# A change to a kernel

A Trainium2 kernel in Tile for eight cores. Each change is traced through the code before it is run; then its result is given, and at the end why.

## The inputs

From the reference program:

~~~python
kernel_name = 'mk_audio_tower_d1_tok_audfeat1024_r4_880198'
~~~

The reference program's inputs, by name, type and shape, before any split over the cores:

~~~text
x: bfloat16 [8, 750, 256]
L0_tok_conv_w: bfloat16 [256, 256, 2]
L0_tok_conv_b: bfloat16 [256]
L0_tok_ln_gamma: bfloat16 [256]
L0_tok_ln_beta: bfloat16 [256]
L0_attn_W_qkv: bfloat16 [256, 3072]
L0_attn_W_out: bfloat16 [1024, 256]
L0_ffn_router_w: bfloat16 [256, 8]
L0_ffn_router_b: bfloat16 [8]
L0_ffn_w1: bfloat16 [8, 256, 2048]
L0_ffn_b1: bfloat16 [8, 2048]
L0_ffn_w2: bfloat16 [8, 1024, 256]
L0_ffn_b2: bfloat16 [8, 256]
~~~

## The kernel

This version passes the check below.

~~~python
from contextlib import ExitStack
import concourse.bass as bass
from concourse import mybir
from concourse.libnrt import PhysicalAddress, get_dma_mask_from_physical, logical_to_physical_core_id
BF = mybir.dt.bfloat16
F32 = mybir.dt.float32
F16 = mybir.dt.float16
I32 = mybir.dt.int32
ALU = mybir.AluOpType
ACT = mybir.ActivationFunctionType
EngineType = mybir.EngineType
AX = mybir.AxisListType
P = 125
NT = 3
T = 375
NE = 8
CAP = 128
EPS = 1e-5
WORST = CAP
BASE = (0, T - 2 * CAP, T - CAP)
LAST = (NE - 3, NE - 2, NE - 1)
ROW = 512
OFF = [0, 0, 375]
def input_shard_spec():
    return {"x": (("core_a", "core_b", "hbm"), None, None)}
def kernel(tc, ins, outs):
    nc = tc.nc
    out = outs[0]
    x = ins["x"]
    with (
        tc.sbuf_pool(name="const", bufs=1) as cp,
        tc.sbuf_pool(name="work", bufs=2) as wp,
        tc.psum_pool(name="psm", bufs=4) as pm,
    ):
        es = ExitStack()
        pb = es.enter_context(tc.psum_pool(name="psb", bufs=2))
        ap_ = es.enter_context(tc.sbuf_pool(name="early", bufs=1))
        def mm_tile(shape, dtype=F32):
            return pm.tile(shape, dtype, name="mm", tag="mm")
        onesf = cp.tile([128, 128], BF, name="onesf")
        nc.vector.memset(onesf[:], 1.0)
        ident = cp.tile([128, 128], BF, name="ident")
        nc.gpsimd.affine_select(
            out=ident[:], in_=onesf[:], pattern=[[-1, 128]], compare_op=ALU.is_equal, fill=0.0, base=0,
            channel_multiplier=1,
        )
        half = cp.tile([128, 128], BF, name="half")
        nc.vector.tensor_scalar(out=half[:], in0=ident[:], scalar1=0.5, scalar2=None, op0=ALU.mult)
        neghalf = cp.tile([128, 1], F32, name="neghalf")
        nc.vector.memset(neghalf[:], -0.5)
        wsrc = cp.tile([128, 512], BF, name="wsrc")
        nc.vector.memset(wsrc[:], 0.0)
        def keep_warm(n, cols=512):
            for _ in range(n):
                w = pm.tile([128, 512], F32, name="mm", tag="mm")
                nc.tensor.matmul(w[:, 0:cols], lhsT=wsrc[:, 0:128], rhs=wsrc[:, 0:cols], start=True, stop=True)
        warm_act = cp.tile([1, 1], F32, name="warm_act")
        nc.vector.memset(warm_act[:], 0.0)
        nc.scalar.activation(out=warm_act[:], in_=warm_act[:], func=ACT.Exp)
        rows = cp.tile([128, 768], BF, name="rows")
        nc.vector.memset(rows[:], 0.0)
        xv = x[0, :, :].flatten().rearrange("(c p f) -> p c f", c=NT, p=P)
        x_sb = ap_.tile([P, NT, 512], BF, name="x_sb")
        cw_sb = ap_.tile([128, 2, 512], BF, name="cw_sb")
        nc.sync.dma_start(
            out=cw_sb[:],
            in_=ins["L0_tok_conv_w"][:, :, :].flatten().rearrange("(c p f) -> p c f", c=2, p=128),
        )
        nc.sync.dma_start(out=x_sb[:, 0, :], in_=xv[:, 0, :])
        nc.sync.dma_start(out=x_sb[:, 1:3, :], in_=xv[:, 1:3, :])
        nc.sync.dma_start(out=rows[0:1, 0:256], in_=ins["L0_tok_conv_b"][None, :])
        nc.sync.dma_start(out=rows[0:1, 256:512], in_=ins["L0_tok_ln_gamma"][None, :])
        nc.sync.dma_start(out=rows[0:1, 512:768], in_=ins["L0_tok_ln_beta"][None, :])
        wqkv = ap_.tile([128, 2, 3072], BF, name="wqkv")
        wqv = ins["L0_attn_W_qkv"].rearrange("(k p) f -> p k f", p=128)
        for s3 in (0, 1, 2):
            nc.sync.dma_start(out=wqkv[:, :, s3 * 1024:(s3 + 1) * 1024], in_=wqv[:, :, s3 * 1024:(s3 + 1) * 1024])
        rbp = cp.tile([128, 1, NE], BF, name="rbp")
        nc.gpsimd.memset(rbp[:], 0.0)
        nc.gpsimd.dma_start(out=rbp[0:1, 0, :], in_=ins["L0_ffn_router_b"][None, :])
        wout = cp.tile([128, 8, 256], BF, name="wout")
        nc.sync.dma_start(out=wout[:], in_=ins["L0_attn_W_out"].rearrange("(k p) f -> p k f", p=128))
        rw = cp.tile([128, 2, 8], BF, name="rw")
        nc.sync.dma_start(out=rw[:], in_=ins["L0_ffn_router_w"].rearrange("(k p) f -> p k f", p=128))
        b1s = cp.tile([128, 2048], BF, name="b1s")
        nc.gpsimd.memset(b1s[:], 0.0)
        nc.sync.dma_start(out=b1s[0:8, :], in_=ins["L0_ffn_b1"][:, :])
        b2s = cp.tile([8, 256], BF, name="b2s")
        nc.sync.dma_start(out=b2s[:], in_=ins["L0_ffn_b2"][:, :])
        w1 = cp.tile([128, NE, 2, 2048], BF, name="w1")
        w2 = cp.tile([128, NE, 8, 256], BF, name="w2")
        for e in range(NE):
            nc.sync.dma_start(
                out=w1[:, e, :, :], in_=ins["L0_ffn_w1"][e, :, :].rearrange("(k p) f -> p k f", p=128)
            )
            nc.sync.dma_start(
                out=w2[:, e, :, :], in_=ins["L0_ffn_w2"][e, :, :].rearrange("(k p) f -> p k f", p=128)
            )
        ut = cp.tile([128, 128], BF, name="ut")
        nc.gpsimd.affine_select(
            out=ut[:], in_=onesf[:], pattern=[[1, 128]], compare_op=ALU.is_gt, fill=0.0, base=0,
            channel_multiplier=-1,
        )
        iota = cp.tile([128, NE * CAP], F16, name="iota")
        nc.gpsimd.iota(iota[:], pattern=[[1, NE * CAP]], base=0, channel_multiplier=0,
                       allow_small_or_imprecise_dtypes=True)
        iem8 = cp.tile([128, NE], F32, name="iem8")
        nc.gpsimd.iota(iem8[:], pattern=[[1, NE]], base=-8, channel_multiplier=0,
                       allow_small_or_imprecise_dtypes=True)
        eoff = cp.tile([128, NT, NE], BF, name="eoff")
        nc.gpsimd.memset(eoff[:], 0.0)
        nc.gpsimd.iota(eoff[0:1, :, :], pattern=[[0, NT], [CAP, NE]], base=0, channel_multiplier=0,
                       allow_small_or_imprecise_dtypes=True)
        pidx = cp.tile([128, NT], F32, name="pidx")
        for j in range(NT):
            nc.gpsimd.iota(pidx[:, j:j + 1], pattern=[[0, 1]], base=BASE[j], channel_multiplier=1,
                           allow_small_or_imprecise_dtypes=True)
        ecap = cp.tile([128, NE], F32, name="ecap")
        nc.gpsimd.iota(ecap[:], pattern=[[CAP, NE]], base=0, channel_multiplier=0,
                       allow_small_or_imprecise_dtypes=True)
        ut8 = cp.tile([8, NE], F16, name="ut8")
        nc.gpsimd.tensor_copy(ut8[:], ut[0:8, 0:8])
        identh = cp.tile([128, 128], F16, name="identh")
        nc.gpsimd.tensor_copy(identh[:], ident[:])
        cwt = ap_.tile([128, 2, 2, 256], BF, name="cwt")
        xt = ap_.tile([128, NT, 4, P], BF, name="xt")
        def x_transpose(c):
            tp = mm_tile([128, 4, 128], BF)
            for q in range(4):
                nc.tensor.transpose(tp[:, q, 0:P], x_sb[:, c, q * 128:(q + 1) * 128], ident[0:P, 0:P])
            (nc.scalar.copy if c else nc.vector.tensor_copy)(xt[:, c, :, :], tp[:, :, 0:P])
        cbig = pb.tile([P, 2, 512], F32, name="cbig", tag="big")
        cbig2 = pb.tile([P, 2, 512], F32, name="cbig", tag="big")
        cps = [cbig[:, 0, 0:256], cbig2[:, 0, 0:256], mm_tile([P, 256])[:]]
        def conv(c):
            ps = cps[c]
            for k in range(2):
                for ih in range(2):
                    q = k * 2 + ih
                    nc.tensor.matmul(ps, lhsT=xt[:, c, q, :], rhs=cwt[:, k, ih, :], start=(q == 0), stop=False,
                                     skip_group_check=(q != 0))
                    nc.tensor.matmul(ps[:, ih * 128:(ih + 1) * 128], lhsT=xt[:, c, q, :], rhs=half[:],
                                     start=False, stop=False, skip_group_check=True)
            nc.tensor.matmul(ps, lhsT=onesf[:, 0:P], rhs=rows[:, 0:256], start=False, stop=True)
        with tc.manual_schedule(engines={EngineType.PE}):
            keep_warm(4)
            keep_warm(1, 256)
            cwv = cw_sb[:].rearrange("p c (i k) -> p c k i", k=2)
            for k in range(2):
                tp = mm_tile([128, 2, 256], BF)
                for ih in range(2):
                    for oc in range(2):
                        nc.tensor.transpose(
                            tp[:, ih, oc * 128:(oc + 1) * 128], cwv[:, oc, k, ih * 128:(ih + 1) * 128], ident[:]
                        )
                (nc.vector.tensor_copy if k else nc.scalar.copy)(cwt[:, k, :, :], tp[:])
            gb = cp.tile([128, 512], F32, name="gb")
            g_ps = mm_tile([128, 512])
            x_transpose(0)
            keep_warm(1, 256)
            x_transpose(1)
            conv(0)
            nc.tensor.matmul(g_ps[:], lhsT=onesf[:], rhs=rows[:, 256:768], start=True, stop=True)
            nc.scalar.copy(gb[:], g_ps[:])
            conv(1)
            x_transpose(2)
            conv(2)
            keep_warm(13)
        class LN:
            def __init__(self, src):
                self.src = src
            def stats(self):
                self.st = wp.tile([P, nc.vector.BN_STATS_DIM], F32, name="st", bufs=4)
                nc.vector.bn_stats(out=self.st[:], in_=self.src)
            def aggr(self, pool_eps=True):
                mv = wp.tile([P, nc.vector.BN_AGGR_DIM], F32, name="mv", bufs=6)
                nc.vector.bn_aggr(out=mv[:], in_=self.st[:])
                rstd = wp.tile([P, 1], F32, name="rstd", bufs=6)
                (nc.gpsimd if pool_eps else nc.vector).tensor_scalar(
                    out=rstd[:], in0=mv[:, 1:2], scalar1=EPS, scalar2=None, op0=ALU.add)
                self.pow = nc.gpsimd.tensor_tensor(out=rstd[:], in0=rstd[:], in1=neghalf[0:P, :], op=ALU.pow)
                self.mu, self.rstd = mv[:, 0:1], rstd[:]
            def apply(self, dst):
                nc.vector.tensor_scalar(out=dst, in0=self.src, scalar1=self.mu, scalar2=self.rstd,
                                        op0=ALU.subtract, op1=ALU.mult)
            def apply_act(self, dst):
                nb = wp.tile([P, 1], F32, name="nb", bufs=3)
                nc.gpsimd.tensor_scalar(out=nb[:], in0=self.mu, scalar1=self.rstd, scalar2=-1.0,
                                        op0=ALU.mult, op1=ALU.mult)
                nc.scalar.activation(out=dst, in_=self.src, func=ACT.Identity, bias=nb[:], scale=self.rstd)
        def transpose_to(dstT, src, c):
            tp = mm_tile([128, 2, 128], BF)
            for k in range(2):
                nc.tensor.transpose(tp[:, k, 0:P], src[0:P, c, k * 128:(k + 1) * 128], ident[0:P, 0:P])
            nc.scalar.copy(dstT[:, :, c * P:(c + 1) * P], tp[:, :, 0:P])
        h = cp.tile([P, NT, 256], F32, name="h")
        n1 = ap_.tile([P, NT, 256], BF, name="n1")
        nT = ap_.tile([128, 2, T], BF, name="nT")
        la = [LN(cps[c]) for c in range(NT)]
        lb = [LN(h[:, c, :]) for c in range(NT)]
        t1s = [wp.tile([P, 256], F32, name="t1", bufs=3) for c in range(NT)]
        def ln_t(c):
            nc.vector.scalar_tensor_tensor(out=t1s[c][:], in0=cps[c], scalar=la[c].mu, in1=gb[0:P, 0:256],
                                           op0=ALU.subtract, op1=ALU.mult)
        def ln_h(c):
            nc.vector.scalar_tensor_tensor(out=h[:, c, :], in0=t1s[c][:], scalar=la[c].rstd,
                                           in1=gb[0:P, 256:512], op0=ALU.mult, op1=ALU.add)
        vaug = cp.tile([P, NT, 16, 65], BF, name="vaug")
        nc.gpsimd.memset(vaug[:, :, :, 64:65], 1.0)
        qk = cp.tile([128, 2, 8, T], BF, name="qk")
        def qk_proj(hp):
            for s in range(2):
                ps = mm_tile([128, T])
                for k in range(2):
                    col = s * 1024 + hp * 128
                    nc.tensor.matmul(ps[:], lhsT=wqkv[:, k, col:col + 128], rhs=nT[:, k, :], start=(k == 0),
                                     stop=(k == 1))
                (nc.scalar.copy if s == 0 else nc.vector.tensor_copy)(qk[:, s, hp, :], ps[:])
        def v_proj(c, half_):
            ps = mm_tile([P, 512])
            for k in range(2):
                col = 2048 + half_ * 512
                nc.tensor.matmul(ps[:], lhsT=nT[:, k, c * P:(c + 1) * P], rhs=wqkv[:, k, col:col + 512],
                                 start=(k == 0), stop=(k == 1))
            (nc.scalar.copy if half_ == 0 else nc.vector.tensor_copy)(
                vaug[:, c, half_ * 8:(half_ + 1) * 8, 0:64], ps[:].rearrange("p (h d) -> p h d", d=64))
        with tc.manual_schedule(engines={EngineType.DVE, EngineType.Pool, EngineType.PE}):
            la[0].stats()
            la[0].aggr(False)
            ln_t(0)
            la[1].stats()
            la[1].aggr()
            ln_h(0)
            ln_t(1)
            lb[0].stats()
            lb[0].aggr(False)
            la[2].stats()
            la[2].aggr()
            ln_h(1)
            ln_t(2)
            lb[1].stats()
            lb[0].apply_act(n1[:, 0, :])
            transpose_to(nT, n1, 0)
            lb[1].aggr(False)
            ln_h(2)
            lb[2].stats()
            lb[2].aggr(False)
            lb[1].apply(n1[:, 1, :])
            v_proj(0, 0)
            transpose_to(nT, n1, 1)
            lb[2].apply(n1[:, 2, :])
            v_proj(0, 1)
            transpose_to(nT, n1, 2)
            v_proj(1, 0)
            qk_proj(0)
            v_proj(1, 1)
            hhi = ap_.tile([P, NT, 256], BF, name="hhi")
            hlo = ap_.tile([P, NT, 256], BF, name="hlo")
            for c in range(NT):
                nc.gpsimd.tensor_copy(hhi[:, c, :], h[:, c, :])
                nc.gpsimd.tensor_tensor(out=hlo[:, c, :], in0=h[:, c, :], in1=hhi[:, c, :], op=ALU.subtract)
        O = ap_.tile([P, NT, 1024], BF, name="O")
        OT = cp.tile([128, 8, T], BF, name="OT")
        rall = cp.tile([P, 8, 2, 3, 1], F32, name="rall")
        pts = {}
        pta = [ap_.tile([P, 2, 512], BF, name=f"pta{i}") for i in range(3)]
        ptb = [ap_.tile([P, 2, 256], BF, name=f"ptb{i}") for i in range(3)]
        for a_, b_ in zip(pta, ptb):
            nc.gpsimd.memset(a_[:, :, 500:512], 0.0)
            nc.gpsimd.memset(b_[:, :, 250:256], 0.0)
        def qk_block(dst, hp, j):
            lo = j * P
            for hh in range(2):
                b = hh * 64
                nc.tensor.matmul(dst[:, hh, :], lhsT=qk[b:b + 64, 1, hp, lo:lo + P], rhs=qk[b:b + 64, 0, hp, lo:T],
                                 start=True, stop=True)
        def mask(blk):
            nc.gpsimd.affine_select(out=blk, in_=blk, pattern=[[0, 2], [1, P]], compare_op=ALU.is_ge, fill=0.0,
                                    base=0, channel_multiplier=-1)
        def scores_02(hp):
            pt = pts[hp][0]
            sc = pb.tile([P, 2, 512], F32, name="sc", tag="big")
            qk_block(sc[:, :, 0:375], hp, 0)
            qk_block(sc[:, :, 375:500], hp, 2)
            nc.scalar.activation(out=pt[:, :, 0:500], in_=sc[:, :, 0:500], func=ACT.Exp, scale=0.125)
            mask(pt[:, :, 0:P])
            mask(pt[:, :, 375:375 + P])
        def scores_1(hp):
            pts[hp] = pta[hp % 3], ptb[hp % 3]
            pt1 = pts[hp][1]
            sc = pb.tile([P, 2, 512], F32, name="sc", tag="big")
            qk_block(sc[:, :, 0:250], hp, 1)
            nc.scalar.activation(out=pt1[:, :, 0:250], in_=sc[:, :, 0:250], func=ACT.Exp, scale=0.125)
            mask(pt1[:, :, 0:P])
        def attend(hp):
            pt, pt1 = pts.pop(hp)
            av = mm_tile([128, 2, 3, 65])
            for hh in range(2):
                for i in range(3):
                    for j in range(i + 1):
                        o = OFF[j] + (i - j) * P
                        nc.tensor.matmul(av[:, hh, i, :], lhsT=(pt1 if j == 1 else pt)[:, hh, o:o + 128], rhs=vaug[:, j, hp * 2 + hh, :],
                                         start=(j == 0), stop=(j == i))
            r = rall[:, hp, :, :, :]
            nc.vector.reciprocal(r, av[0:P, :, :, 64:65])
            nc.vector.tensor_tensor(
                out=O[:, :, hp * 128:(hp + 1) * 128].rearrange("p i (h d) -> p h i d", h=2),
                in0=av[0:P, :, :, 0:64], in1=r.to_broadcast([P, 2, 3, 64]), op=ALU.mult,
            )
        def o_transpose(hp, src, act=False):
            tp = mm_tile([128, 3, 128], BF)
            for i in range(3):
                nc.tensor.transpose(tp[:, i, 0:P], src[0:P, i, hp * 128:(hp + 1) * 128], ident[0:P, 0:P])
            (nc.scalar.copy if act else nc.vector.tensor_copy)(OT[:, hp, :].rearrange("p (i t) -> p i t", i=3), tp[:, :, 0:P])
        h2 = cp.tile([P, NT, 256], F32, name="h2")
        n2 = cp.tile([128, NT, 256], BF, name="n2")
        nc.gpsimd.memset(n2[:], 0.0)
        slot = cp.tile([128, NT, 1], F32, name="slot")
        nc.gpsimd.memset(slot[:], -1.0)
        n2T = cp.tile([128, 2, T], BF, name="n2T")
        b1T = cp.tile([128, 16, NE], F32, name="b1T")
        wps = []
        def b1_transpose():
            tp = mm_tile([128, 16, 16], BF)
            for m in range(16):
                nc.tensor.transpose(tp[:, m, 0:8], b1s[0:8, m * 128:(m + 1) * 128], ident[0:8, 0:8])
            nc.vector.tensor_copy(b1T[:], tp[:, :, 0:8])
        def out_proj(c, hps_, first=False):
            if first:
                nc.tensor.matmul(wps[c], lhsT=ident[0:P, 0:P], rhs=hhi[:, c, :], start=True, stop=False)
                nc.tensor.matmul(wps[c], lhsT=ident[0:P, 0:P], rhs=hlo[:, c, :], start=False, stop=False)
            for hp in hps_:
                nc.tensor.matmul(wps[c], lhsT=OT[:, hp, c * P:(c + 1) * P], rhs=wout[:, hp, :], start=False,
                                 stop=(hp == 7))
        with tc.manual_schedule(engines={EngineType.PE}):
            scores_1(0)
            scores_02(0)
            qk_proj(1)
            v_proj(2, 0)
            v_proj(2, 1)
            qk_proj(2)
            for hp in range(7):
                scores_1(hp + 1)
                scores_02(hp + 1)
                if hp < 5:
                    qk_proj(hp + 3)
                if hp == 6:
                    scr = cp.tile([1, 1], F32, name="scr")
                    nc.scalar.activation(out=scr[:], in_=pts[7][0][0:1, 0, 490:491], func=ACT.Sigmoid)
                attend(hp)
                if hp:
                    o_transpose(hp - 1, O)
                if hp == 5:
                    b1_transpose()
            wob = pb.tile([P, 2, 512], F32, name="wob", tag="big")
            wob2 = pb.tile([P, 2, 512], F32, name="wob", tag="big")
            wps += [wob[:, 0, 0:256], wob2[:, 0, 0:256], mm_tile([P, 256])[:]]
            out_proj(0, range(6), True)
            attend(7)
            o_transpose(6, O, True)
            out_proj(1, range(6), True)
            o_transpose(7, O)
            out_proj(0, (6,))
            out_proj(1, (6,))
            out_proj(2, (), True)
            out_proj(0, (7,))
            out_proj(1, (7,))
            out_proj(2, range(8))
            lc = [LN(wps[c]) for c in range(NT)]
            mv2 = cp.tile([P, NT, nc.vector.BN_AGGR_DIM], F32, name="mv2")
            rs2 = cp.tile([P, NT], F32, name="rs2")
            def rstd2(lo, hi):
                nc.vector.tensor_scalar(out=rs2[:, lo:hi], in0=mv2[:, lo:hi, 1], scalar1=EPS, scalar2=None, op0=ALU.add)
                return nc.gpsimd.tensor_tensor(out=rs2[:, lo:hi], in0=rs2[:, lo:hi],
                                               in1=neghalf[0:P, :].to_broadcast([P, hi - lo]), op=ALU.pow)
            with tc.manual_schedule(engines={EngineType.DVE, EngineType.Activation}):
                lc[0].stats()
                lc[1].stats()
                for c in range(NT):
                    if c == 2:
                        lc[c].stats()
                    nc.vector.bn_aggr(out=mv2[:, c, :], in_=lc[c].st[:])
                    nc.scalar.copy(h2[:, c, :], wps[c])
                    lc[c].src, lc[c].mu, lc[c].rstd = h2[:, c, :], mv2[:, c, 0:1], rs2[:, c:c + 1]
                    if c:
                        last_pow = rstd2(*((0, 2) if c == 1 else (2, 3)))
                es.close()
                lp_ = es.enter_context(tc.sbuf_pool(name="late", bufs=1, reuse_waits="tile"))
                pl = es.enter_context(tc.psum_pool(name="psl", bufs=1, reuse_waits="tile"))
                hgs = [pl.tile([128, 4, CAP], F32, name=f"hg{i}") for i in range(2)]
                has = [pl.tile([128, 4, CAP], F32, name=f"ha{i}") for i in range(2)]
                def zero_fill(t_):
                    nc.tensor.matmul(t_[:].rearrange("p a b -> p (a b)"), lhsT=wsrc[:, 0:128], rhs=wsrc[:], start=True,
                                     stop=True)
                for t_ in hgs + has + has[0:1]:
                    zero_fill(t_)
                for c in range(NT):
                    lc[c].apply(n2[0:P, c, :])
                    transpose_to(n2T, n2, c)
            lg = mm_tile([P, NT, NE])
            for c in range(NT):
                nc.tensor.matmul(lg[:, c, :], lhsT=onesf[:, 0:P], rhs=rbp[:, 0, :], start=True, stop=False)
                for k in range(2):
                    nc.tensor.matmul(lg[:, c, :], lhsT=n2T[:, k, c * P:(c + 1) * P], rhs=rw[:, k, :], start=False,
                                     stop=(k == 1))
            g2 = [mm_tile([128, 4, CAP]) for _ in range(2)]
            for t_ in g2:
                zero_fill(t_)
        okm = cp.tile([P, 48], F32, name="okm")
        rflat = rall[:].rearrange("p a b c d -> p (a b c d)")
        nc.gpsimd.tensor_scalar(out=okm[:], in0=rflat, scalar1=1e-25, scalar2=None, op0=ALU.is_ge)
        okm2 = cp.tile([P, 48], F32, name="okm2")
        nc.gpsimd.tensor_scalar(out=okm2[:], in0=rflat, scalar1=1e25, scalar2=None, op0=ALU.is_le)
        nc.gpsimd.tensor_tensor(out=okm[:], in0=okm[:], in1=okm2[:], op=ALU.mult)
        bad = cp.tile([P, 1], F32, name="bad")
        nc.vector.tensor_reduce(out=bad[:], in_=okm[:], axis=AX.X, op=ALU.min)
        badb = cp.tile([P, 1], BF, name="badb")
        nc.gpsimd.tensor_scalar(out=badb[:], in0=bad[:], scalar1=-512.0, scalar2=512.0, op0=ALU.mult, op1=ALU.add)
        oh = cp.tile([P, NT, NE], BF, name="oh")
        i8 = iem8[0:P, None, :].to_broadcast([P, NT, NE])
        def top1(lg):
            mx = wp.tile([P, NT, 1], F32, name="mx")
            nc.vector.tensor_reduce(out=mx[:], in_=lg[:], axis=AX.X, op=ALU.max)
            ge = wp.tile([P, NT, NE], F32, name="ge")
            nc.vector.tensor_tensor(out=ge[:], in0=lg[:], in1=mx[:].to_broadcast([P, NT, NE]), op=ALU.is_ge)
            nc.vector.tensor_tensor(out=ge[:], in0=ge[:], in1=i8, op=ALU.mult)
            idx = wp.tile([P, NT, 1], F32, name="idx")
            nc.vector.tensor_reduce(out=idx[:], in_=ge[:], axis=AX.X, op=ALU.min)
            nc.vector.tensor_tensor(out=oh[:], in0=i8, in1=idx[:].to_broadcast([P, NT, NE]), op=ALU.is_equal)
        mx1 = cp.tile([P, NT, 1], F32, name="mx1")
        nc.vector.tensor_reduce(out=mx1[:], in_=lg[:], axis=AX.X, op=ALU.max)
        nc.vector.tensor_tensor(out=oh[:], in0=lg[:], in1=mx1[:].to_broadcast([P, NT, NE]), op=ALU.is_ge)
        cnt = mm_tile([1, NE])
        cum = mm_tile([P, NT, NE])
        cntT = hgs[0][0:NE, 0, 0:1]
        with tc.manual_schedule(engines={EngineType.PE}):
            nc.tensor.matmul(cum[:], lhsT=onesf[:, 0:P], rhs=eoff[:], start=True, stop=False)
            nc.tensor.matmul(cnt[:], lhsT=onesf[0:P, 0:1], rhs=badb[:].to_broadcast([P, NE]), start=True, stop=False)
            for c in range(NT):
                nc.tensor.matmul(cnt[:], lhsT=onesf[0:P, 0:1], rhs=oh[:, c, :], start=False, stop=(c == 2))
            nc.tensor.matmul(cum[:, 1:3, :], lhsT=onesf[0:P, 0:P], rhs=oh[:, 0:2, :], start=False, stop=False,
                             skip_group_check=True)
            nc.tensor.matmul(cum[:, 2, :], lhsT=onesf[0:P, 0:P], rhs=oh[:, 0, :], start=False, stop=False,
                             skip_group_check=True)
            nc.tensor.matmul(cum[:], lhsT=ut[0:P, 0:P], rhs=oh[:], start=False, stop=True)
            for c in range(NT):
                nc.tensor.matmul(cntT, lhsT=oh[:, c, :], rhs=onesf[0:P, 0:1], start=(c == 0), stop=(c == 2))
            g3 = [mm_tile([128, 4, CAP]) for _ in range(2)]
            for t_ in has + g3:
                zero_fill(t_)
        worst = lp_.tile([1, 1], I32, name="worst")
        cnt_i = lp_.tile([1, NE], I32, name="cnt_i")
        cnt_f = lp_.tile([1, NE], F32, name="cnt_f")
        csum = lp_.tile([1, 2], F32, name="csum")
        nc.vector.tensor_scalar(out=cnt_i[:], in0=cnt[:], scalar1=1.0, scalar2=float(CAP), op0=ALU.max, op1=ALU.min)
        rk = cp.tile([P, NT, NE], F32, name="rk")
        nc.vector.tensor_tensor(out=rk[:], in0=cum[:], in1=oh[:], op=ALU.mult)
        nc.vector.tensor_reduce(out=slot[0:P, :, :], in_=rk[:], axis=AX.X, op=ALU.add)
        regs = [nc.tensor.alloc_register(name=f"cnt{e}") for e in range(NE)]
        one_r = nc.tensor.alloc_register(name="one")
        nc.tensor.reg_mov(one_r, 1)
        sreg = [nc.tensor.shape_register(e) for e in range(NE)]
        eng = nc.scalar
        rr = [eng.alloc_register(name=f"acnt{e}") for e in range(NE)]
        one = eng.alloc_register(name="aone")
        eng.reg_mov(one, 1)
        asr = [eng.shape_register(e) for e in range(NE)]
        for g in range(2):
            gs = slice(g * 4, g * 4 + 4)
            nc.tensor.load(regs[gs], cnt_i[0:1, gs])
            nc.tensor.move_shape(sreg[gs], [[(one_r, r), (one_r, one_r), (one_r, one_r), (one_r, one_r)]
                                            for r in regs[gs]])
            eng.load(rr[gs], cnt_i[0:1, gs])
            eng.move_shape(asr[gs], [[(one, r), (one, one), (one, one), (one, one)] for r in rr[gs]])
        perm = lp_.tile([128, NT, NE * CAP], BF, name="perm")
        xg = lp_.tile([128, 2, NE * CAP], BF, name="xg")
        pieces = ((0, 2), (2, 5), (5, 8))
        for e0, e1 in pieces:
            cs = slice(e0 * CAP, e1 * CAP)
            for c in range(NT):
                nc.vector.tensor_scalar(out=perm[:, c, cs], in0=iota[:, cs], scalar1=slot[:, c, :], scalar2=None,
                                        op0=ALU.is_equal)
        def gather(i):
            e0, e1 = pieces[i]
            for k in range(2):
                ps = ((hgs[1], has[1]), g2, g3)[i][k]
                for e in range(e0, e1):
                    for c in range(NT):
                        nc.tensor.matmul(ps[:, e - e0, :].shape_from_register(sreg[e]),
                                         lhsT=n2[:, c, k * 128:(k + 1) * 128],
                                         rhs=perm[:, c, e * CAP:(e + 1) * CAP].shape_from_register(sreg[e]),
                                         start=(c == 0), stop=(c == NT - 1))
                (nc.vector.tensor_copy if k and i else nc.scalar.copy)(
                    xg[:, k, e0 * CAP:e1 * CAP], ps[:, 0:e1 - e0, :].rearrange("p a b -> p (a b)"))
        nc.vector.tensor_copy(cnt_f[:], cnt[:])
        cntb = lp_.tile([NE, 1], F16, name="cntb")
        nc.vector.tensor_copy(cntb[:], cntT)
        permT = lp_.tile([128, NT, T], BF, name="permT")
        ohT = lp_.tile([8, NT, P], BF, name="ohT")
        slot16 = lp_.tile([P, NT, 1], F16, name="slot16")
        slotb = lp_.tile([128, T], F16, name="slotb")
        off_i = lp_.tile([1, NE], I32, name="off_i")
        def sorted_slots():
            ps = mm_tile([P, NE])
            nc.tensor.matmul(ps[:], lhsT=cntb[:].to_broadcast([NE, P]), rhs=ut8[:], start=True, stop=True)
            nc.vector.tensor_scalar(out=off_i[:], in0=ps[0:1, :], scalar1=0.0, scalar2=float(T), op0=ALU.max,
                                    op1=ALU.min)
            so = wp.tile([P, 1, NE], F32, name="so")
            nc.vector.tensor_tensor(out=so[:, 0, :], in0=ps[:], in1=ecap[0:P, :], op=ALU.subtract)
            sd = wp.tile([P, NT, NE], F32, name="sd")
            nc.vector.tensor_tensor(out=sd[:], in0=oh[:], in1=so[:].to_broadcast([P, NT, NE]), op=ALU.mult)
            sr = wp.tile([P, NT, 1], F32, name="sr")
            nc.vector.tensor_reduce(out=sr[:], in_=sd[:], axis=AX.X, op=ALU.add)
            return nc.vector.tensor_tensor(out=slot16[:], in0=sr[:], in1=slot[0:P, :, :], op=ALU.add)
        def perm_transposed():
            ps = mm_tile([128, T])
            for c in range(NT):
                nc.tensor.matmul(ps[:, c * P:(c + 1) * P], lhsT=slot16[:, c, :].to_broadcast([P, 128]),
                                 rhs=identh[0:P, 0:P], start=True, stop=True)
            nc.scalar.copy(slotb[:], ps[:])
            for j in range(NT):
                nc.gpsimd.tensor_scalar(out=permT[:, j, :], in0=slotb[:], scalar1=pidx[:, j:j + 1], scalar2=None,
                                        op0=ALU.is_equal)
        def oh_transpose():
            tp = mm_tile([8, NT, 128], BF)
            for c in range(NT):
                nc.tensor.transpose(tp[:, c, 0:P], oh[:, c, :], ident[0:P, 0:P])
            nc.vector.tensor_copy(ohT[:], tp[:, :, 0:P])
        ths = [lp_.tile([128, 4, CAP], F32, name=f"th{i}") for i in range(2)]
        with tc.issue_after(last_pow.ins):
            for t_ in ths:
                nc.gpsimd.memset(t_[:], 0.0)
        every = lp_.tile([P, NT, 8, 256], BF, name="every")
        fin = lp_.tile([P, NT, 256], BF, name="fin")
        eoh = lp_.tile([128, NE, CAP], BF, name="eoh")
        yT = lp_.tile([128, 2, ROW], BF, name="yT")
        Y = [lp_.tile([128, 256], BF, name=f"Y{j}") for j in range(NT)]
        with tc.issue_after(last_pow.ins):
            nc.gpsimd.memset(eoh[:], 1.0)
            nc.gpsimd.affine_select(out=eoh[:], in_=eoh[:], pattern=[[-1, NE], [0, CAP]], compare_op=ALU.is_equal,
                                    fill=0.0, base=0, channel_multiplier=1)
            nc.gpsimd.memset(yT[:], 0.0)
        zs, Ys = {}, {}
        def up(e, hf):
            if hf == 0:
                zs[e] = wp.tile([128, 8, CAP], BF, name="z")
            z, hg, ha, th = zs[e], hgs[hf], has[hf], ths[hf]
            rhs = [xg[:, k, e * CAP:(e + 1) * CAP].shape_from_register(sreg[e]) for k in range(2)]
            oner = eoh[:, e, :].shape_from_register(sreg[e])
            for ag, hps in ((1, hg), (0, ha)):
                for m in range(4):
                    col = ag * 1024 + (hf * 4 + m) * 128
                    dst = hps[:, m, :].shape_from_register(sreg[e])
                    for k in range(2):
                        nc.tensor.matmul(dst, lhsT=w1[:, e, k, col:col + 128], rhs=rhs[k], start=(k == 0),
                                         stop=(k == 1 and (ag == 1 or hf * 4 + m >= 6)))
                    if ag == 0 and hf * 4 + m < 6:
                        nc.tensor.matmul(dst, lhsT=b1s[:, col:col + 128], rhs=oner, start=False, stop=True)
            for m in range(4):
                nc.scalar.activation(out=th[:, m, :].shape_from_register(asr[e]),
                                     in_=hg[:, m, :].shape_from_register(asr[e]), func=ACT.Sigmoid,
                                     bias=b1T[:, 8 + hf * 4 + m, e:e + 1])
            w = 4 - hf * 2
            nc.vector.tensor_tensor(out=z[:, hf * 4:hf * 4 + w, :], in0=ha[:, 0:w, :], in1=th[:, 0:w, :], op=ALU.mult)
            for m in range(w, 4):
                nc.vector.scalar_tensor_tensor(out=z[:, hf * 4 + m, :], in0=ha[:, m, :],
                                               scalar=b1T[:, hf * 4 + m, e:e + 1], in1=th[:, m, :], op0=ALU.add,
                                               op1=ALU.mult)
        def down(e):
            z = zs.pop(e)
            for d in range(2):
                for m in range(8):
                    nc.tensor.matmul(yps[:, d, :].shape_from_register(sreg[e]),
                                     lhsT=w2[:, e, m, d * 128:(d + 1) * 128],
                                     rhs=z[:, m, :].shape_from_register(sreg[e]), start=(m == 0), stop=(m == 7))
            nc.scalar.copy(yT[:, :, bass.ds(offs[e], CAP)], yps[:])
        def to_rows(j):
            ps = mm_tile([128, 2, 128], BF)
            for d in range(2):
                nc.tensor.transpose(ps[:, d, :], yT[:, d, BASE[j]:BASE[j] + CAP], ident[:])
            nc.vector.tensor_copy(Y[j][:], ps[:].rearrange("p a b -> p (a b)"))
        def combine(j):
            n = BASE[j + 1] - BASE[j] if j < 2 else CAP
            for c in (2, 0, 1):
                nc.tensor.matmul(fps[c], lhsT=permT[0:n, j, c * P:(c + 1) * P], rhs=Y[j][0:n, :], start=False,
                                 stop=(j == 2), skip_group_check=(c < 2))
        with tc.manual_schedule(engines={EngineType.PE}):
            gather(0)
            gather(1)
            for e in range(NE):
                up(e, 0)
                if e == 0:
                    gather(2)
                    s16 = sorted_slots()
                if e - 2 == LAST[0]:
                    to_rows(0)
                up(e, 1)
                if e == 0:
                    perm_transposed()
                    oh_transpose()
                    with tc.issue_after(s16.ins):
                        nc.vector.tensor_reduce(out=csum[:, 0:1], in_=cnt_f[:], axis=AX.X, op=ALU.add)
                        nc.vector.tensor_reduce(out=csum[:, 1:2], in_=cnt_f[:], axis=AX.X, op=ALU.max)
                        nc.vector.tensor_scalar(out=worst[:], in0=csum[:, 0:1], scalar1=float(CAP - T), scalar2=csum[:, 1:2], op0=ALU.add,
                                                op1=ALU.max)
                if e == 1:
                    yps = mm_tile([128, 2, CAP])
                    nc.tensor.matmul(yps[:].rearrange("p a b -> p (a b)"), lhsT=wsrc[:, 0:128], rhs=wsrc[:, 0:256],
                                     start=True, stop=True)
                    f01, f2 = mm_tile([P, 2, 256]), mm_tile([P, 256])
                    fps = [f01[:, 0, :], f01[:, 1, :], f2[:]]
                    nc.tensor.matmul(f01[:].rearrange("p a b -> p (a b)"), lhsT=wsrc[:, 0:P], rhs=wsrc[:], start=True,
                                     stop=True)
                    for c in range(NT):
                        nc.tensor.matmul(fps[c], lhsT=ohT[:, c, :], rhs=b2s[:], start=(c == 2), stop=False,
                                         skip_group_check=(c < 2))
                if e == 1:
                    _, offs = nc.values_load_multi_w_load_instructions(
                        off_i[:], engines={EngineType.Activation}, min_val=0, max_val=T,
                        skip_runtime_bounds_check_because="clamped to this range when written")
                if e >= 1:
                    down(e - 1)
                if e - 2 == LAST[0]:
                    combine(0)
            to_rows(1)
            down(NE - 1)
            combine(1)
            to_rows(2)
            combine(2)
            for c in (2, 0, 1):
                nc.vector.tensor_tensor(out=fin[:, c, :], in0=fps[c], in1=h2[:, c, :], op=ALU.add)
        def guarded_attention(O_):
            for hp in range(8):
                for hh in range(2):
                    b, hd = hh * 64, hp * 2 + hh
                    for i in range(NT):
                        W = (i + 1) * P
                        ps = mm_tile([P, T])
                        nc.tensor.matmul(ps[:, 0:W], lhsT=qk[b:b + 64, 0, hp, i * P:W], rhs=qk[b:b + 64, 1, hp, 0:W],
                                         start=True, stop=True)
                        sc = wp.tile([P, T], F32, name="gsc")
                        nc.scalar.mul(sc[:, 0:W], ps[:, 0:W], 0.125)
                        nc.gpsimd.affine_select(out=sc[:, i * P:W], in_=sc[:, i * P:W], pattern=[[-1, P]],
                                                compare_op=ALU.is_ge, fill=-1e30, base=0, channel_multiplier=1)
                        nm = wp.tile([P, 1], F32, name="gnm")
                        nc.vector.tensor_reduce(out=nm[:], in_=sc[:, 0:W], axis=AX.X, op=ALU.max)
                        nc.vector.tensor_scalar(out=nm[:], in0=nm[:], scalar1=-1.0, scalar2=None, op0=ALU.mult)
                        sm = wp.tile([P, 1], F32, name="gsm")
                        pr = wp.tile([P, T], BF, name="gpr")
                        nc.scalar.activation(out=pr[:, 0:W], in_=sc[:, 0:W], func=ACT.Exp, bias=nm[:])
                        tp = mm_tile([128, NT, 128], BF)
                        for j in range(i + 1):
                            nc.tensor.transpose(tp[0:P, j, 0:P], pr[:, j * P:(j + 1) * P], ident[0:P, 0:P])
                        prT = wp.tile([P, NT, P], BF, name="gprT")
                        nc.scalar.copy(prT[:, 0:i + 1, :], tp[0:P, 0:i + 1, 0:P])
                        av = mm_tile([P, 65])
                        for j in range(i + 1):
                            nc.tensor.matmul(av[:], lhsT=prT[:, j, :], rhs=vaug[:, j, hd, :], start=(j == 0),
                                             stop=(j == i))
                        nc.vector.reciprocal(sm[:], av[:, 64:65])
                        nc.vector.tensor_scalar(out=O_[0:P, i, hd * 64:(hd + 1) * 64], in0=av[:, 0:64], scalar1=sm[:],
                                                scalar2=None, op0=ALU.mult)
                o_transpose(hp, O_)
        zg = perm[:].rearrange("p a b -> p (a b)")[:, 0:8 * T].rearrange("p (m t) -> p m t", m=8)
        def general(fin):
            guarded_attention(perm)
            lgs = wp.tile([P, NT, NE], F32, name="glg")
            for c in range(NT):
                ps = mm_tile([P, 256])
                for hp in range(8):
                    nc.tensor.matmul(ps[:], lhsT=OT[:, hp, c * P:(c + 1) * P], rhs=wout[:, hp, :], start=(hp == 0),
                                     stop=(hp == 7))
                nc.vector.tensor_tensor(out=h2[:, c, :], in0=ps[:], in1=h[:, c, :], op=ALU.add)
                ln = LN(h2[:, c, :])
                ln.stats()
                ln.aggr()
                ln.apply(n2[0:P, c, :])
                transpose_to(n2T, n2, c)
                ps = mm_tile([P, NE])
                nc.tensor.matmul(ps[:], lhsT=onesf[:, 0:P], rhs=rbp[:, 0, :], start=True, stop=False)
                for k in range(2):
                    nc.tensor.matmul(ps[:], lhsT=n2T[:, k, c * P:(c + 1) * P], rhs=rw[:, k, :], start=False,
                                     stop=(k == 1))
                nc.vector.tensor_copy(lgs[:, c, :], ps[:])
            top1(lgs)
            ohf = wp.tile([P, NT, NE], F32, name="goh")
            nc.vector.tensor_copy(ohf[:], oh[:])
            z = zg
            for e in range(NE):
                for m in range(8):
                    pa, pg = mm_tile([128, T]), mm_tile([128, T])
                    for ps, col in ((pg, 1024 + m * 128), (pa, m * 128)):
                        for k in range(2):
                            nc.tensor.matmul(ps[:], lhsT=w1[:, e, k, col:col + 128], rhs=n2T[:, k, :], start=(k == 0),
                                             stop=(k == 1))
                    sg = wp.tile([128, T], F32, name="gsg")
                    nc.scalar.activation(out=sg[:], in_=pg[:], func=ACT.Sigmoid, bias=b1T[:, 8 + m, e:e + 1])
                    nc.vector.scalar_tensor_tensor(out=z[:, m, :], in0=pa[:], scalar=b1T[:, m, e:e + 1], in1=sg[:],
                                                   op0=ALU.add, op1=ALU.mult)
                for c in range(NT):
                    ps = mm_tile([P, 256])
                    nc.tensor.matmul(ps[:], lhsT=ident[0:8, e:e + 1].to_broadcast([8, P]), rhs=b2s[:], start=True,
                                     stop=False)
                    for m in range(8):
                        nc.tensor.matmul(ps[:], lhsT=z[:, m, c * P:(c + 1) * P], rhs=w2[:, e, m, :], start=False,
                                         stop=(m == 7))
                    nc.vector.scalar_tensor_tensor(out=h2[:, c, :], in0=ps[:], scalar=ohf[:, c, e:e + 1],
                                                   in1=h2[:, c, :], op0=ALU.mult, op1=ALU.add)
            for c in range(NT):
                nc.gpsimd.tensor_copy(fin[:, c, :], h2[:, c, :])
        wv = nc.values_load(worst[0:1, 0:1], min_val=0, max_val=1 << 20,
                            skip_runtime_bounds_check_because="only compared, never an address")
        with tc.If(wv > WORST, preferred_fallthrough_block=False):
            general(fin)
        ov = out.rearrange("r (c p) d -> p c r d", p=P)
        with tc.collective(replica_groups=[list(range(8))], shared_outs=[every[:]], sems=NT) as cc:
            for arm in tc.SwitchCoreId([EngineType.Pool, EngineType.SP], n=128):
                me = arm.pa.phys
                base = arm.logical - arm.logical % 8
                rank = arm.logical % 8
                if rank:
                    dst = logical_to_physical_core_id(base)
                    pa = PhysicalAddress.from_phys(dst, node_id=arm.node_id_4)
                    for c in (2, 0, 1):
                        cc.remote_dma(
                            every[:, c, rank, :], fin[:, c, :], remote_sem=cc.sems[c], pid=pa.pnc,
                            routing_id=pa.rid, dma_engine_mask=get_dma_mask_from_physical(me, dst),
                        )
                else:
                    cc.wait_entry_barrier(synchronizes=[every[:]])
                    nc.sync.dma_start(out=ov[:, :, 0, :], in_=fin[:])
                    for c in (2, 0, 1):
                        inc = 0
                        for r in range(1, 8):
                            m = get_dma_mask_from_physical(logical_to_physical_core_id(base + r), me)
                            inc += bin(m).count("1")
                        cc.wait_inc(cc.sems[c], inc, acquire=[every[:, c, 1:8, :]])
                        nc.sync.dma_start(out=ov[:, c, 1:8, :], in_=every[:, c, 1:8, :])
        es.close()
~~~

## The check

Each version is built for the chip and then run in the instruction-level simulator with its race detector on. The run must end, and the outputs must be finite and agree with the reference within bounds. A version can fail by a data race, a semaphore race, a deadlock, NaN or inf, wrong values, a read of memory that it has not written, or a refusal by the build. The simulator fills memory that was never written with NaN and refuses most reads of bytes that still belong to an earlier tile. Tile gives a tile its slot at its first write; tiles of one tag take their slots in the order in which the code first writes them, while other ready work may be reordered; a deadlock over slots is found when the kernel is built.

## Change 1, to the kernel above

~~~diff
--- before.py
+++ after.py
@@ -478,7 +478,7 @@
         for e0, e1 in pieces:
             cs = slice(e0 * CAP, e1 * CAP)
             for c in range(NT):
-                nc.vector.tensor_scalar(out=perm[:, c, cs], in0=iota[:, cs], scalar1=slot[:, c, :], scalar2=None,
+                last_perm = nc.vector.tensor_scalar(out=perm[:, c, cs], in0=iota[:, cs], scalar1=slot[:, c, :], scalar2=None,
                                         op0=ALU.is_equal)
         def gather(i):
             e0, e1 = pieces[i]
@@ -503,15 +503,16 @@
         def sorted_slots():
             ps = mm_tile([P, NE])
             nc.tensor.matmul(ps[:], lhsT=cntb[:].to_broadcast([NE, P]), rhs=ut8[:], start=True, stop=True)
-            nc.vector.tensor_scalar(out=off_i[:], in0=ps[0:1, :], scalar1=0.0, scalar2=float(T), op0=ALU.max,
-                                    op1=ALU.min)
             so = wp.tile([P, 1, NE], F32, name="so")
-            nc.vector.tensor_tensor(out=so[:, 0, :], in0=ps[:], in1=ecap[0:P, :], op=ALU.subtract)
             sd = wp.tile([P, NT, NE], F32, name="sd")
-            nc.vector.tensor_tensor(out=sd[:], in0=oh[:], in1=so[:].to_broadcast([P, NT, NE]), op=ALU.mult)
             sr = wp.tile([P, NT, 1], F32, name="sr")
-            nc.vector.tensor_reduce(out=sr[:], in_=sd[:], axis=AX.X, op=ALU.add)
-            return nc.vector.tensor_tensor(out=slot16[:], in0=sr[:], in1=slot[0:P, :, :], op=ALU.add)
+            with tc.issue_after(last_perm.ins):
+                nc.vector.tensor_scalar(out=off_i[:], in0=ps[0:1, :], scalar1=0.0, scalar2=float(T), op0=ALU.max,
+                                        op1=ALU.min)
+                nc.vector.tensor_tensor(out=so[:, 0, :], in0=ps[:], in1=ecap[0:P, :], op=ALU.subtract)
+                nc.vector.tensor_tensor(out=sd[:], in0=oh[:], in1=so[:].to_broadcast([P, NT, NE]), op=ALU.mult)
+                nc.vector.tensor_reduce(out=sr[:], in_=sd[:], axis=AX.X, op=ALU.add)
+                return nc.vector.tensor_tensor(out=slot16[:], in0=sr[:], in1=slot[0:P, :, :], op=ALU.add)
         def perm_transposed():
             ps = mm_tile([128, T])
             for c in range(NT):
@@ -541,6 +542,8 @@
                                     fill=0.0, base=0, channel_multiplier=1)
             nc.gpsimd.memset(yT[:], 0.0)
         zs, Ys = {}, {}
+        def pe_bias(e):
+            return 8 if e < NE - 1 else 6
         def up(e, hf):
             if hf == 0:
                 zs[e] = wp.tile([128, 8, CAP], BF, name="z")
@@ -553,14 +556,14 @@
                     dst = hps[:, m, :].shape_from_register(sreg[e])
                     for k in range(2):
                         nc.tensor.matmul(dst, lhsT=w1[:, e, k, col:col + 128], rhs=rhs[k], start=(k == 0),
-                                         stop=(k == 1 and (ag == 1 or hf * 4 + m >= 6)))
-                    if ag == 0 and hf * 4 + m < 6:
+                                         stop=(k == 1 and (ag == 1 or hf * 4 + m >= pe_bias(e))))
+                    if ag == 0 and hf * 4 + m < pe_bias(e):
                         nc.tensor.matmul(dst, lhsT=b1s[:, col:col + 128], rhs=oner, start=False, stop=True)
             for m in range(4):
                 nc.scalar.activation(out=th[:, m, :].shape_from_register(asr[e]),
                                      in_=hg[:, m, :].shape_from_register(asr[e]), func=ACT.Sigmoid,
                                      bias=b1T[:, 8 + hf * 4 + m, e:e + 1])
-            w = 4 - hf * 2
+            w = min(4, pe_bias(e) - hf * 4)
             nc.vector.tensor_tensor(out=z[:, hf * 4:hf * 4 + w, :], in0=ha[:, 0:w, :], in1=th[:, 0:w, :], op=ALU.mult)
             for m in range(w, 4):
                 nc.vector.scalar_tensor_tensor(out=z[:, hf * 4 + m, :], in0=ha[:, m, :],
@@ -573,7 +576,7 @@
                     nc.tensor.matmul(yps[:, d, :].shape_from_register(sreg[e]),
                                      lhsT=w2[:, e, m, d * 128:(d + 1) * 128],
                                      rhs=z[:, m, :].shape_from_register(sreg[e]), start=(m == 0), stop=(m == 7))
-            nc.scalar.copy(yT[:, :, bass.ds(offs[e], CAP)], yps[:])
+            nc.vector.tensor_copy(yT[:, :, bass.ds(offs[e], CAP)], yps[:])
         def to_rows(j):
             ps = mm_tile([128, 2, 128], BF)
             for d in range(2):
@@ -585,17 +588,17 @@
                 nc.tensor.matmul(fps[c], lhsT=permT[0:n, j, c * P:(c + 1) * P], rhs=Y[j][0:n, :], start=False,
                                  stop=(j == 2), skip_group_check=(c < 2))
         with tc.manual_schedule(engines={EngineType.PE}):
+            s16 = sorted_slots()
             gather(0)
             gather(1)
             for e in range(NE):
                 up(e, 0)
                 if e == 0:
                     gather(2)
-                    s16 = sorted_slots()
                 if e - 2 == LAST[0]:
                     to_rows(0)
                 up(e, 1)
-                if e == 0:
+                if e == 2:
                     perm_transposed()
                     oh_transpose()
                     with tc.issue_after(s16.ins):
@@ -607,6 +610,7 @@
                     yps = mm_tile([128, 2, CAP])
                     nc.tensor.matmul(yps[:].rearrange("p a b -> p (a b)"), lhsT=wsrc[:, 0:128], rhs=wsrc[:, 0:256],
                                      start=True, stop=True)
+                if e == 3:
                     f01, f2 = mm_tile([P, 2, 256]), mm_tile([P, 256])
                     fps = [f01[:, 0, :], f01[:, 1, :], f2[:]]
                     nc.tensor.matmul(f01[:].rearrange("p a b -> p (a b)"), lhsT=wsrc[:, 0:P], rhs=wsrc[:], start=True,
@@ -616,7 +620,7 @@
                                          skip_group_check=(c < 2))
                 if e == 1:
                     _, offs = nc.values_load_multi_w_load_instructions(
-                        off_i[:], engines={EngineType.Activation}, min_val=0, max_val=T,
+                        off_i[:], engines={EngineType.DVE}, min_val=0, max_val=T,
                         skip_runtime_bounds_check_because="clamped to this range when written")
                 if e >= 1:
                     down(e - 1)
~~~

### Trace

1. Diff, hunk by hunk.
 - The perm loop names its instruction `last_perm`.
 - `sorted_slots()` wraps five DVE instructions (`off_i`, `so`, `sd`, `sr`, `slot16`) in `tc.issue_after(last_perm.ins)`. Its PSUM tile `ps` is still tag "mm".
 - `pe_bias(e)` is added: 8 for e = 0..6, 6 for e = 7. `up` uses it in the `stop` flag, the bias matmul and `w`.
 - `down` copies `yps` to `yT` on VectorE instead of ScalarE.
 - `s16 = sorted_slots()` moves from after `gather(2)` to before `gather(0)`, inside the PE manual schedule.
 - `perm_transposed`, `oh_transpose` and the `worst` arithmetic move from e == 0 to e == 2.
 - `f01, f2` and the b2 matmuls move from e == 1 to e == 3.
 - `offs` is loaded on DVE instead of Activation.

2. `last_perm`. After the loops it names the instruction for piece (5, 8), c = 2. The added edge is DVE to DVE and the five instructions come later in code. Does perm depend on anything in `sorted_slots`? It reads `iota` and `slot`; `slot` comes from `rk`, written earlier. No cycle comes from this edge.

3. Inputs of the moved `sorted_slots`. Its matmul reads `cntb` and `ut8`. `nc.vector.tensor_copy(cntb[:], cntT)` stands before the PE block, and `ut8` is written at the start by GpSimd. `ecap`, `oh` and `slot` are also written earlier. Every read has its writer before it under the same name.

4. The "mm" slots at the new place. The pool is `tc.psum_pool(name="psm", bufs=4)`, and every `mm_tile` carries `tag="mm"`. First writes in code order from the router on:
 - `lg`: the router matmuls.
 - `g2[0]`, `g2[1]`: `for t_ in g2: zero_fill(t_)`.
 - `cum`, then `cnt`: the two matmuls that open the next PE block.
 - `g3[0]`, `g3[1]`: `for t_ in has + g3: zero_fill(t_)`.
 - then, in this version, `ps` of `sorted_slots`.

 With four slots, `lg`, `g2[0]`, `g2[1]` and `cum` fill them all. `cnt` takes the slot of `lg` once `mx1` and `oh` have read it. `g3[0]` and `g3[1]` take the slots of `cum` (after `rk`) and `cnt` (after `cnt_i` and `cnt_f`). Those DVE readers wait only on PE work that is ahead of the g3 fills, so these steps can proceed. The live set is now `g2[0]`, `g2[1]`, `g3[0]`, `g3[1]`: four of four.

5. Can any of those four be free before `ps` is first written? In `gather`, `ps = ((hgs[1], has[1]), g2, g3)[i][k]`. So `gather(1)` writes both g2 tiles with matmuls and copies them to `xg`; `gather(2)` does the same with g3. A tile is released only after all its accessors. So g2 stays held until the copies of `gather(1)`, and g3 until those of `gather(2)`.

6. Could `gather(0)` free a slot? It uses `hgs[1]` and `has[1]`, from pool "psl" with its own names, not "mm". It releases nothing in this tag. Nor is there an unused bank: psm has 4 banks and psl has `hg0`, `hg1`, `ha0`, `ha1`, together the 8 banks that the Trainium skill gives for PSUM per partition.

7. Could the scheduler move the `ps` matmul behind `gather(1)`? The block is `with tc.manual_schedule(engines={EngineType.PE})`, and the new first line in it is `s16 = sorted_slots()`, followed by `gather(0)` and `gather(1)`. PE order is therefore the code order: the matmul of `ps`, then gather(0), then gather(1). The matmul of `ps` waits for a slot of g2 or g3; the release needs matmuls of `gather(1)` or `gather(2)`, which are behind it on PE. This is a cycle with no way out.

8. The old position as a count check. There `sorted_slots` followed `gather(2)`, so the matmuls of both g2 and g3 were already ahead of `ps`, and their copies on ScalarE and VectorE free slots without later PE work. The count of four is consistent with that version.

9. The bias change. For e = 0..6, hf = 1: `w = min(4, 8 - 4)` = 4, and `range(4, 4)` is empty; m = 6 and 7 get the bias matmul with `stop=True`, and their k = 1 matmul has `stop` false. For e = 7, hf = 1: w = 2, and m = 2, 3 keep the vector add. For hf = 0, w = 4 for every e. Rows 8..127 of `b1s` are zeroed by memset and `eoh` selects row e, so the sum is the same bias.

10. `down` on VectorE: `yps` is F32 in PSUM, `yT` is bf16 in SBUF, one PSUM input, legal. The offset register must live on the engine that uses it, and the load now names `EngineType.DVE`. `off_i` is clamped to 0..375, and 375 + 128 = 503 is within `ROW` = 512.

11. Later moves. `perm_transposed` at e = 2 writes `permT`, first read by `combine(0)` at e = 7. `ohT` is written at e = 2 and read by the b2 matmuls at e = 3. `fps` is set at e = 3 and read from e = 7. Long-lived "mm" tiles then are `yps`, `f01`, `f2`: three, leaving one for `to_rows`. These hold.

12. Weighing. The one fault is at the moved `sorted_slots()`: a fifth "mm" tile is asked for while g2 and g3 hold all four slots, and PE is pinned to an order in which their releases come later. It depends on no timing, so it comes first on every schedule, and the slot allocation at build should meet it before any simulation. The forecast is a deadlock over PSUM slots, reported by the build.

Verdict before the run: it deadlocks (chance of passing: 4 in 100).

### Result

The version deadlocked.

~~~text
concourse.bass_interp.DeadlockException: Deadlock detected!
Tile mm_962 (needed by I-963, InstMatmult from kernel.py::505) is waiting for a slot of tag 'mm' (without tag= or offset=, a tile's tag is its name) of pool 'psm' (bufs=4); all of that tag's slots are held by mm_869, mm_870, mm_902, mm_903.
If the tiles on a line above must be live at the same time, raise bufs= for their tag or give some of them another tag.
Core 0, ins I-967, InstTensorScalarPtr from kernel.py::510 deadlocked waiting for instruction I-963, InstMatmult from kernel.py::505 to complete in instruction I-967
Core 0, ins I-968, InstTensorTensor from kernel.py::512 deadlocked waiting for instruction I-963, InstMatmult from kernel.py::505 to complete in instruction I-968
Core 0, ins I-968, InstTensorTensor from kernel.py::512 deadlocked waiting for instruction I-967, InstTensorScalarPtr from kernel.py::510 to start in instruction I-968
Core 0, ins I-969, InstTensorTensor from kernel.py::513 deadlocked waiting for instruction I-968, InstTensorTensor from kernel.py::512 to complete in instruction I-969
Core 0, ins I-970, InstTensorReduce from kernel.py::514 deadlocked waiting for instruction I-969, InstTensorTensor from kernel.py::513 to complete in instruction I-970
Core 0, ins I-971, InstTensorTensor from kernel.py::515 deadlocked waiting for instruction I-970, InstTensorReduce from kernel.py::514 to complete in instruction I-971
Core 0, ins I-972, InstMatmult from kernel.py::489 deadlocked waiting for instruction I-963, InstMatmult from kernel.py::505 to start in instruction I-972
Core 0, ins I-973, InstMatmult from kernel.py::489 deadlocked waiting for instruction I-972, InstMatmult from kernel.py::489 to start in instruction I-973
Core 0, ins I-974, InstMatmult from kernel.py::489 deadlocked waiting for instruction I-973, InstMatmult from kernel.py::489 to start in instruction I-974
Core 0, ins I-975, InstMatmult from kernel.py::489 deadlocked waiting for instructio
~~~

## Trying a fix

Steps 4 to 7 found this fault. `mm_962`, first written by I-963 at line 505, is `ps` of `sorted_slots`; the four holders are likely g2 (`mm_869`, `mm_870`) and g3 (`mm_902`, `mm_903`). I-972 at line 489 waits behind I-963. The message is cut. The repair must supply PSUM outside tag "mm"; `has[0]` is idle until `up(0, 0)`, so the early position survives.

~~~diff
--- before.py
+++ after.py
@@ -502,6 +502,6 @@
         off_i = lp_.tile([1, NE], I32, name="off_i")
         def sorted_slots():
-            ps = mm_tile([P, NE])
-            nc.tensor.matmul(ps[:], lhsT=cntb[:].to_broadcast([NE, P]), rhs=ut8[:], start=True, stop=True)
+            ps = has[0][0:P, 0, 0:NE]
+            nc.tensor.matmul(ps, lhsT=cntb[:].to_broadcast([NE, P]), rhs=ut8[:], start=True, stop=True)
             so = wp.tile([P, 1, NE], F32, name="so")
             sd = wp.tile([P, NT, NE], F32, name="sd")
@@ -510,5 +510,5 @@
                 nc.vector.tensor_scalar(out=off_i[:], in0=ps[0:1, :], scalar1=0.0, scalar2=float(T), op0=ALU.max,
                                         op1=ALU.min)
-                nc.vector.tensor_tensor(out=so[:, 0, :], in0=ps[:], in1=ecap[0:P, :], op=ALU.subtract)
+                nc.vector.tensor_tensor(out=so[:, 0, :], in0=ps, in1=ecap[0:P, :], op=ALU.subtract)
                 nc.vector.tensor_tensor(out=sd[:], in0=oh[:], in1=so[:].to_broadcast([P, NT, NE]), op=ALU.mult)
                 nc.vector.tensor_reduce(out=sr[:], in_=sd[:], axis=AX.X, op=ALU.add)
~~~

The matmul no longer asks for an "mm" slot, and gather(0) uses only `hgs[1]` and `has[1]`. `up(0, 0)` overwrites `has[0]` after the DVE reads of `off_i` and `so`, which need no later PE work. Columns beyond a count keep finite values. Later "mm" tiles fit: `yps`, `f01`, `f2` plus one temporary. The remaining risk is a hidden fault in the copies through DVE offset registers, which the build never reached. Chance of passing: 85 in 100.

The patched version passed the check.

The run confirms that the deadlock is gone and that no second fault shows in the check; the patched version was not run on a chip. The patch cures the fault and keeps the early place. It gives up some freedom: the first `ha` matmul of `up(0, 0)` must now wait for the reads into `off_i` and `so`, which stand behind `last_perm`. The text before the run says that the repair must supply PSUM outside tag "mm"; that is too strict. By the code, a call right after `gather(1)` would also find a slot that can be freed, because the matmuls of `gather(1)` are then ahead of it on PE; no run tested that.

## Why change 1 failed

The rule comes from the message and the code: a fifth live tile of a four-slot tag cannot be placed ahead, in a pinned order, of the work that frees a slot. Before the change, `sorted_slots()` stood behind `gather(2)`, so all the gather matmuls that the release of a slot needs were already ahead of it on PE.

On a chip. The build stops while the instructions are being ordered, so no program exists and nothing reaches a chip.

The trace in hindsight. The forecast was right, and by the true cause: steps 4 to 7 decided it, and the result confirms the answer of step 7 that PE cannot run the gathers first. The patched version keeps the early place of `sorted_slots()`, the bias change, the VectorE copy with its DVE offsets and the later moves, so steps 9 to 11 hold for the check.

To carry over. When a matmul that takes a new tile of a shared PSUM tag is moved earlier in a pinned PE order, list the tiles then live in that tag, including those reserved early by a zero fill, and, if they fill all its slots, check that some release does not depend on PE work behind the moved matmul.
